# Layer-normed state-space scan block followed by a low-rank-adapted gated feed-forward

A Trainium2 kernel in raw Bass, and a series of changes to it. Each change is traced through the code, then its result is given.

The kernel normalises 1024 tokens, projects them, applies a 4-tap convolution, and runs a state-space scan over 128 heads in 8 groups of 16 heads and 8 chunks of 128 tokens; the gated result is projected into `acc`, and a second normalisation and a feed-forward with low-rank terms follow. Each engine runs its own stream, and semaphores with running counts order the streams. For every chunk the SP queue loads cumulative sums into four quarters of `decay`, GpSimd adds `far` above the causal limit, ScalarE takes `ACT.Exp` with a per-token bias, and VectorE multiplies by `cb`. TensorE then uses the quarters as stationary operands in `inside`, and the SP queue reloads a quarter once `y_psum` counts it. Projections such as `wx_product` use operands split into a high and a low part.

## The inputs

The reference program's inputs, by name, type and shape:

~~~text
L0_attn_input_states: float32 [2, 512, 512]
L0_attn_in_proj_w: float32 [18560, 512]
L0_attn_conv_w: float32 [10240, 1, 4]
L0_attn_conv_b: float32 [10240]
L0_attn_dt_bias: float32 [128]
L0_attn_A_log: float32 [128]
L0_attn_D: float32 [128]
L0_attn_norm_w: float32 [8192]
L0_attn_out_w: float32 [512, 8192]
L0_ffn_w1: float32 [1376, 512]
L0_ffn_w3: float32 [1376, 512]
L0_ffn_w2: float32 [512, 1376]
L0_ffn_lora_A1: float32 [16, 512]
L0_ffn_lora_B1: float32 [1376, 16]
L0_ffn_lora_A3: float32 [16, 512]
L0_ffn_lora_B3: float32 [1376, 16]
L0_ffn_lora_A2: float32 [16, 1376]
L0_ffn_lora_B2: float32 [512, 16]
~~~

## The kernel

This version passes the check below. Parts that the changes do not touch are left out, as marked.

~~~python
from contextlib import ExitStack
import concourse.bass as bass
from concourse import mybir
F32 = mybir.dt.float32
F32R = mybir.dt.float32r
ALU = mybir.AluOpType
ACT = mybir.ActivationFunctionType
P = 128
BATCH, SEQ, HID = 2, 512, 512
TOK = BATCH * SEQ
KT = HID // P
HEADS, HDIM, GROUPS = 128, 64, 8
GH = HEADS // GROUPS
GCH = GH * HDIM
CT = GCH // P
INTER = HEADS * HDIM
CHUNKS = TOK // P
SEQ_CHUNKS = SEQ // P
TILES = CT + 2
HALVES = TILES * BATCH
TAPS = 4
CONV = INTER + 2 * GROUPS * P
FFN = 1376
FT = -(-FFN // P)
FLAST = FFN - (FT - 1) * P
RANK = 16
LORA_SCALE = 32.0 / 16.0
EPS = 1e-5
QUARTERS = 4
QH = GH // QUARTERS
RING = 2
PIECE = KT * P
GATE_PIECES = KT * GCH // PIECE
WPIECES = GATE_PIECES + CT
FRAW = 4
FSPLIT = 8
FHID = 4
FLATE = 3
CB_AT, COPY_AT, SCORES_AT = 8, 11, 13
SILU_LAG = 3
FAR = 1.0e38
EARLY = 2
LN_AT, ECUM_AT, TURN_COLS_AT, COLS_AT, FIRST_GAPS_AT = 1, (5, 7), (8, 10, 12, 14), (9, 11, 13, 15), 14
DT_AT, SCORES_TILE = (1, 2), 8
W_AT = [w for w in range(GATE_PIECES)] + [GATE_PIECES + w * 3 // 2 for w in range(CT)]
STACK = 3 * 2 * RANK
LA_COLS = KT * STACK + 2
NPAR = TILES * TAPS + TILES + CT
CONV_B0 = TILES * TAPS
NORM0 = CONV_B0 + TILES
CUM, DT, ELAST, ECUM = range(4)
def head_u(b):
    return 3 * b + 2
def head_dt(b):
    return 3 * BATCH + (4 + 2 * SEQ_CHUNKS) * b + 3
def head_cum(b):
    return head_dt(b) + 1 + SEQ_CHUNKS
def head_last(b):
    return head_cum(b) + SEQ_CHUNKS
def act_e(b):
    return BATCH + b + 1
def act_sig(b):
    return 2 * BATCH + 1 + b + 1
def act_ln(b):
    return 3 * BATCH + 1 + b + 1
def act_elast(b):
    return 4 * BATCH + 1 + 2 * (b + 1)
ACT_CDEC = act_elast(BATCH - 1) + 1
UP_ORDER = [(0, 0), (1, 0), (0, 1), (1, 1)] + [(m, b) for m in range(2, FT) for b in range(BATCH)]
def up_done(m):
    return UP_ORDER.index((m, BATCH - 1)) + 1
def rows_of(m):
    return P if m < FT - 1 else FLAST
def build(nc, x_in, wx_in, w_in, wdt_in, par_in, dt_bias_in, a_log_in, d_in,
          w1_in, w3_in, w2_in, la_in, lb_in, l2_in, out):
    rows_dram = nc.dram_tensor("cum_scratch", (CHUNKS, HEADS, P), F32, kind="Internal").ap()
    cols_dram = nc.dram_tensor("cols_scratch", (GROUPS, P, 4 * CHUNKS * GH), F32, kind="Internal").ap()
    cdec_dram = nc.dram_tensor("cdec_scratch", (HEADS, CHUNKS), F32, kind="Internal").ap()
    with ExitStack() as ctx:
        def sb(name, shape, dt=F32):
            return ctx.enter_context(nc.sbuf_tensor(name, shape, dt))
        def sem(name):
            return ctx.enter_context(nc.semaphore(name))
        x_h, x_l = sb("x_h", [P, KT, TOK], F32R), sb("x_l", [P, KT, TOK], F32R)
        wg_h, wg_l = sb("wg_h", [P, KT, GCH], F32R), sb("wg_l", [P, KT, GCH], F32R)
        ow_h, ow_l = sb("ow_h", [P, CT, HID], F32R), sb("ow_l", [P, CT, HID], F32R)
        wx_h, wx_l = sb("wx_h", [P, RING, PIECE], F32R), sb("wx_l", [P, RING, PIECE], F32R)
        gT_h, gT_l = sb("gT_h", [P, CT, P], F32R), sb("gT_l", [P, CT, P], F32R)
        raw = sb("raw", [P, 2 * RING, PIECE])
        raw_x, raw_w = raw[:, 0:RING, :], raw[:, RING:2 * RING, :]
        par = sb("par", [P, NPAR])
        acc = sb("acc", [P, CHUNKS, HID])
        ident = sb("ident", [P, P])
        far = sb("far", [P, P])
        minus_half = sb("minus_half", [P, 1])
        one = sb("one", [P, 1])
        cdecT = sb("cdecT", [P, CHUNKS])
        eps = sb("eps", [P, 1])
        stats = sb("stats", [P, CHUNKS, 6])
        moments = sb("moments", [P, CHUNKS, 2])
        inv_std = sb("inv_std", [P, CHUNKS])
        dt_bias = sb("dt_bias", [P, 1])
        a_log = sb("a_log", [P, 1])
        a_pos = sb("a_pos", [P, 1])
        x_ch = sb("x_ch", [P, CT, TOK])
        bcT = sb("bcT", [P, 2, TOK])
        cols = sb("cols", [P, 4, CHUNKS, GH])
        cdec = sb("cdec", [P, GH, CHUNKS])
        d_row = sb("d_row", [P, GH])
        cum0 = sb("cum0", [P, GH])
        decay = sb("decay", [P, GH, P])
        skip = sb("skip", [P, 2, GCH])
        xdt = sb("xdt", [P, 2, GCH])
        xw = sb("xw", [P, GCH])
        b_tok = sb("b_tok", [P, 2, P])
        cb = sb("cb", [P, 2, P])
        sg = sb("sg", [P, GCH])
        y = sb("y", [P, GCH])
# ... lines 119 to 122 left out
        def tok(c):
            return slice(c * P, (c + 1) * P)
        def seq(b):
            return slice(b * SEQ, (b + 1) * SEQ)
# ... lines 127 to 130 left out
        WIDLE = len(w_raw)
        w_raw = w_raw + [raw_w[:, n, :] for n in range(WPIECES - WIDLE)]
        def xn(k, c):
            if k == 0:
                return skip[:, 0, (c % 2) * HID:(c % 2 + 1) * HID].rearrange("p (k t) -> p k t", k=KT)
            return x_ch[:, 0:KT, tok(c)]
        absz = lnp = decay[:, 0:8, :].rearrange("p h t -> p (h t)")
        expz = fix = decay[:, 8:16, :].rearrange("p h t -> p (h t)")
        onep = dA = sg
        sigz = y
# ... lines 141 to 147 left out
        silu1 = sg[:, :].rearrange("p (b n) -> p b n", b=2)
        lora = decay[:, :, :].rearrange("p h t -> p (h t)")
        la_raw, masks = lora[:, 0:KT * STACK], lora[:, KT * STACK:KT * STACK + 2]
        lb_raw = lora[0:STACK, LA_COLS:LA_COLS + FFN]
# ... lines 152 to 157 left out
        bank = [ctx.enter_context(nc.psum_tensor(f"bank{i}", [P, 512], F32)) for i in range(8)]
        proj, xt, yb, cbb, ob = bank[0:2], bank[2:4], bank[4:6], bank[6], bank[7]
        conv_bank = proj + yb
        dt_bank = (cbb, ob)
        low_bank = yb
        def norm_bank(k, c):
            return (xt + yb)[c % 4] if k == 0 else cbb if c < CHUNKS - 1 else yb[1]
        x_loaded = [sem(f"x_loaded{i}") for i in range(CHUNKS)]
        small_loaded = sem("small_loaded")
# ... lines 167 to 169 left out
        cols_loaded = sem("cols_loaded")
        decay_loaded = [sem(f"decay_loaded{q}") for q in range(QUARTERS)]
        rows_stored = sem("rows_stored")
        cdec_stored = sem("cdec_stored")
# ... lines 174 to 180 left out
        const_ready = sem("const_ready")
        pool_step = sem("pool_step")
        stats_ready = sem("stats_ready")
        moments_ready = sem("moments_ready")
# ... lines 185 to 198 left out
        w_l_ready = sem("w_l_ready")
        ow_scaled = sem("ow_scaled")
        proj_ready = sem("proj_ready")
        tap_ready = sem("tap_ready")
        tap_step = sem("tap_step")
        conv_ready = sem("conv_ready")
        x_ready = sem("x_ready")
        xt_ready = sem("xt_ready")
        cb_psum = sem("cb_psum")
        x_copied = sem("x_copied")
        skip_ready = sem("skip_ready")
        xdt_ready = sem("xdt_ready")
        xw_ready = sem("xw_ready")
        b_tok_ready = sem("b_tok_ready")
        cb_ready = sem("cb_ready")
        masked = sem("masked")
        exp_ready = sem("exp_ready")
        score_ready = sem("score_ready")
        y_psum = sem("y_psum")
        z_psum = sem("z_psum")
        st_psum = sem("st_psum")
        gate_psum = sem("gate_psum")
        sg_ready = sem("sg_ready")
        y_sum = sem("y_sum")
        z_ready = sem("z_ready")
        y_total = sem("y_total")
        g_ready = sem("g_ready")
        sq_ready = sem("sq_ready")
        mean_ready = sem("mean_ready")
        rstd_ready = sem("rstd_ready")
        state_decayed = sem("state_decayed")
# ... lines 230 to 259 left out
        def n_state(c):
            return sum(1 for q in range(c) if q % SEQ_CHUNKS < SEQ_CHUNKS - 1)
        def n_inter(c):
            return sum(1 for q in range(c) if q % SEQ_CHUNKS > 0)
        def n_fade(c):
            return sum(1 for q in range(c) if 0 < q % SEQ_CHUNKS < SEQ_CHUNKS - 1)
        NSTATE, NINTER, NFADE = n_state(CHUNKS), n_inter(CHUNKS), n_fade(CHUNKS)
        def half(h):
            return slice(h * 512, (h + 1) * 512)
        def per_head(ap):
            return ap.rearrange("p (h d) -> p h d", h=ap.shape[1] // HDIM)
        def spread(ap, n):
            return ap.unsqueeze(2).broadcast_to([ap.shape[0], ap.shape[1], n])
        def cum_col(c, h):
            return cum0[:, h:h + 1] if c % CHUNKS == 0 else cols[:, CUM, c, h:h + 1]
        def w_part(w, gate_tile, out_tile):
            if w < GATE_PIECES:
                return gate_tile[:, w // 2, half(w % 2)]
            return out_tile[:, w - GATE_PIECES, :]
        def wx_slot(t):
            return (1 + t) % RING
        @block.sync
        def _(sp):
            def load_wx(g, t):
                sp.dma_start(raw_x[:, wx_slot(t), :], wx_in[g, t]).then_inc(wx_loaded[wx_slot(t)], 16)
            def load_w(g, w):
                sp.dma_start(w_raw[w], w_in[g, w]).then_inc(w_loaded[w], 16)
            def load_par(g):
                sp.dma_start(par[:, :], par_in[g]).then_inc(par_loaded, 16)
            def load_cols(g):
                sp.dma_start(cols[:, :, :, :].rearrange("p k c h -> p (k c h)"), cols_dram[g]).then_inc(cols_loaded, 16)
                rows = cdec_dram.rearrange("(g h) c -> g (h c)", g=GROUPS)[g]
                sp.dma_start(cdec[:, :, :].rearrange("p h c -> p (h c)"),
                             rows.unsqueeze(0).broadcast_to([P, GH * CHUNKS])).then_inc(cols_loaded, 16)
                sp.dma_start(d_row[:, :], d_in[g].unsqueeze(0).broadcast_to([P, GH])).then_inc(cols_loaded, 16)
            def load_cum0(g):
                sp.dma_start(cum0[:, :], cols_dram[g, :, 0:GH]).then_inc(cum0_loaded, 16)
            def store_rows(b):
                cs = slice(b * SEQ_CHUNKS, (b + 1) * SEQ_CHUNKS)
                sp.dma_start(rows_dram[cs].rearrange("c h t -> h c t"),
                             ncumT[:, seq(b)].rearrange("p (c t) -> p c t", c=SEQ_CHUNKS)).then_inc(rows_stored, 16)
            def load_decay(g, c, q):
                rows = rows_dram[c].rearrange("(n h) t -> n (h t)", h=QH)[g * QUARTERS + q]
                sp.dma_start(decay[:, q * QH:(q + 1) * QH, :].rearrange("p h t -> p (h t)"),
                             rows.unsqueeze(0).broadcast_to([P, QH * P])).then_inc(decay_loaded[q], 16)
            x_t = x_in.rearrange("(c p) n -> c p n", p=P)
            for c in range(CHUNKS):
# ... lines 307 to 329 left out
            def load_f(p):
                n = KT * rows_of(p // 2)
                src = (w1_in, w3_in)[p % 2][:, (p // 2) * PIECE:(p // 2) * PIECE + n]
                sp.dma_start(raw[:, p % FRAW, 0:n], src).then_inc(f_loaded[p % FRAW], 16)
            def scan(g, following):
                if following is not None:
                    sp.wait_ge(wx_l_ready, g * TILES + TILES + 1)
                    for t in range(RING):
                        load_wx(following, t)
                    sp.wait_ge(w_l_ready, g * WPIECES + WPIECES)
                    for w in range(RING):
                        load_w(following, w)
                    sp.wait_ge(x_ready, g * HALVES + HALVES)
                    load_cum0(following)
                    load_par(following)
                else:
                    sp.wait_ge(wx_l_ready, GROUPS * TILES + 1)
                    sp.wait_ge(w_l_ready, GROUPS * WPIECES)
                    for p in range(FRAW):
                        load_f(p)
                for c in range(CHUNKS):
                    for q in range(QUARTERS):
                        sp.wait_ge(y_psum, (g * CHUNKS + c) * QUARTERS + q + 1)
                        if c + 1 < CHUNKS:
                            load_decay(g, c + 1, q)
                        elif following is not None:
                            load_decay(following, 0, q)
                if following is not None:
                    for w in range(RING, RING + 2):
                        load_w(following, w)
                    sp.wait_ge(g_ready, g * CHUNKS + CHUNKS)
                    for w in range(RING + 2, RING + 8):
                        load_w(following, w)
                    load_cols(following)
                    sp.wait_ge(sq_ready, g * CHUNKS + CHUNKS)
                    for w in range(RING + 8, RING + 10):
                        load_w(following, w)
                    sp.wait_ge(gT_psum, g * (2 * CHUNKS) + 2 * CHUNKS)
                    for w in range(RING + 10, WIDLE):
                        load_w(following, w)
            for t in range(TILES):
                stream(0, t)
                if t == 4:
# ... lines 373 to 379 left out
                    sp.wait_ge(rows_stored, 16 * BATCH)
                    for q in range(QUARTERS):
                        load_decay(0, 0, q)
                if t >= TILES - 4:
# ... lines 384 to 404 left out
            sp.dma_start(skip[0:RANK, 1, :], l2_in[:, HID:HID + GCH]).then_inc(lora2_loaded, 16)
            sp.dma_start(y[0:RANK, 0:FFN - GCH], l2_in[:, HID + GCH:HID + FFN]).then_inc(lora2_loaded, 16)
            for m in range(FT):
                sp.dma_start(w2_raw[m][0:rows_of(m), :], w2_in[0:rows_of(m), m, :]).then_inc(w2_loaded[m], 16)
            for p in range(FRAW, 2 * FT):
                sp.wait_ge(fw_l_ready, p - FRAW + 1)
                load_f(p)
            out_t = out.rearrange("(c p) n -> c p n", p=P)
            for c in range(CHUNKS):
                sp.wait_ge(result_ready, c + 1)
                sp.dma_start(out_t[c], acc[:, c, :]).then_inc(out_stored, 16)
            sp.wait_ge(out_stored, 16 * CHUNKS)
        @block.gpsimd
        def _(pool):
            pool.memset(ident[:, :], 0.0).then_inc(pool_step, 1)
            pool.memset(far[:, :], 0.0).then_inc(pool_step, 1)
            pool.memset(one[:, :], 1.0).then_inc(pool_step, 1)
            pool.memset(minus_half[:, :], -0.5).then_inc(pool_step, 1)
            pool.memset(eps[:, :], EPS).then_inc(pool_step, 1)
            pool.wait_ge(pool_step, 5)
            pool.affine_select(out=ident[:, :], in_=ident[:, :], compare_op=ALU.not_equal, fill=1.0, base=0,
                               pattern=[[-1, P]], channel_multiplier=1).then_inc(const_ready, 1)
            pool.affine_select(out=far[:, :], in_=far[:, :], compare_op=ALU.is_ge, fill=FAR, base=0,
                               pattern=[[1, P]], channel_multiplier=-1).then_inc(const_ready, 1)
            def norm_inverse(k, c):
                n = k * CHUNKS + c
                pool.wait_ge(moments_ready, n + 1)
                pool.tensor_tensor(inv_std[:, c:c + 1], moments[:, c, 1:2], eps[:, :], ALU.add).then_inc(var_ready, 1)
                pool.wait_ge(var_ready, n + 1)
                pool.tensor_tensor(inv_std[:, c:c + 1], inv_std[:, c:c + 1], minus_half[:, :], ALU.pow).then_inc(inv_ready, 1)
            def wx_low(g, t):
                pool.wait_ge(wx_h_ready, g * TILES + t + 2)
                s = wx_slot(t)
                pool.tensor_tensor(wx_l[:, s, :], raw_x[:, s, :], wx_h[:, s, :].bitcast(F32),
                                   ALU.subtract).then_inc(wx_l_ready, 1)
            def w_low(g, w):
                pool.wait_ge(w_h_ready, g * WPIECES + w + 1)
                if w >= GATE_PIECES:
                    n = NORM0 + w - GATE_PIECES
                    pool.tensor_tensor(w_raw[w], w_raw[w], par[:, n:n + 1].broadcast_to([P, PIECE]),
                                       ALU.mult).then_inc(ow_scaled, 1)
                    pool.wait_ge(ow_scaled, g * CT + w - GATE_PIECES + 1)
                dst, src = w_part(w, wg_l, ow_l), w_part(w, wg_h, ow_h)
                pool.tensor_tensor(dst, w_raw[w], src.bitcast(F32), ALU.subtract).then_inc(w_l_ready, 1)
            def skip_of(g, c):
                pool.wait_ge(x_copied, g * CHUNKS + c + 1)
                s = per_head(skip[:, c % 2, :])
                pool.tensor_tensor(s, s, spread(d_row[:, :], HDIM), ALU.mult).then_inc(skip_ready, 1)
            def mask_of(g, c):
                for q in range(QUARTERS):
                    pool.wait_ge(decay_loaded[q], g * (16 * CHUNKS) + 16 * c + 16)
                    d = decay[:, q * QH:(q + 1) * QH, :]
                    pool.tensor_tensor(d, d, far[:, :].unsqueeze(1).broadcast_to([P, QH, P]), ALU.add).then_inc(masked, 1)
            for c in range(CHUNKS):
                norm_inverse(0, c)
                if c == 5:
                    wx_low(0, -1)
            wx_low(0, 0)
            wx_low(0, 1)
            def weights(g, first=False):
                pool.wait_ge(par_loaded, g * 16 + 16)
                for n in range(HALVES):
                    if first and n == 11:
                        mask_of(0, 0)
                    if n % BATCH == 1 and n // BATCH + RING < TILES:
                        wx_low(g, n // BATCH + RING)
                    if n in W_AT:
                        w_low(g, W_AT.index(n))
            def fw_low(p):
                n = KT * rows_of(p // 2)
                pool.wait_ge(fw_h_ready, p + 1)
                pool.tensor_tensor(fw_l[:, p % FSPLIT, 0:n], raw[:, p % FRAW, 0:n], fw_h[:, p % FSPLIT, 0:n].bitcast(F32),
                                   ALU.subtract).then_inc(fw_l_ready, 1)
            def scan(g, last):
                pool.wait_ge(cols_loaded, g * 48 + 48)
                skip_of(g, 0)
                for c in range(CHUNKS):
                    if c + 1 < CHUNKS:
                        skip_of(g, c + 1)
                    if c + 1 < CHUNKS or not last:
                        mask_of(g, c + 1)
                    pool.wait_ge(sq_ready, g * CHUNKS + c + 1)
                    if c >= 2:
                        pool.wait_ge(acc_ready, g * CHUNKS + c - 1)
                    pool.tensor_tensor(mean_sq[:, c % 2:c % 2 + 1], ssq[:, c % 2:c % 2 + 1], eps[:, :],
                                       ALU.add).then_inc(mean_ready, 1)
                    pool.wait_ge(mean_ready, g * CHUNKS + c + 1)
                    pool.tensor_tensor(rstd[:, c % 2:c % 2 + 1], mean_sq[:, c % 2:c % 2 + 1], minus_half[:, :],
                                       ALU.pow).then_inc(rstd_ready, 1)
                    if last and c > 0:
                        norm_inverse(1, c - 1)
                    if last and c == CHUNKS - 2:
                        fw_low(0)
                        fw_low(1)
                    if not last and c >= CHUNKS - RING:
                        wx_low(g, TILES + c - CHUNKS + RING)
            weights(0, True)
            with pool.Fori(0, GROUPS - 1) as g:
                scan(g, False)
                weights(g + 1)
            scan(GROUPS - 1, True)
            pool.wait_ge(la_h_ready, 1)
            pool.tensor_tensor(la_l, la_raw, la_h.bitcast(F32), ALU.subtract).then_inc(la_l_ready, 1)
            fw_low(2)
            fw_low(3)
            norm_inverse(1, CHUNKS - 1)
            pool.wait_ge(inv_ready, 2 * CHUNKS)
            pool.wait_ge(lb_h_ready, FT)
            for m in range(FT):
                mid = slice(2 * RANK, 4 * RANK)
                pool.tensor_tensor(lb[m][mid, :], lb_raw[mid, m * P:m * P + rows_of(m)], lb[m][mid, :].bitcast(F32),
                                   ALU.subtract).then_inc(lb_l_ready, 1)
# ... lines 517 to 525 left out
        def _(act):
            def norm_high(k, c):
                act.wait_ge(xnT_psum, k * CHUNKS + c + 1)
                act.activation(x_h[:, :, tok(c)], norm_bank(k, c)[:, :].rearrange("p (k t) -> p k t", k=KT),
                               ACT.Copy).then_inc(x_h_ready, 1)
# ... lines 531 to 603 left out
            def silu_of(g, n):
                t, b = n // BATCH, n % BATCH
                act.wait_ge(conv_ready, g * HALVES + n + 1)
                dst = bcT[:, t, :] if t < 2 else x_ch[:, t - 2, :]
                act.activation(dst[:, seq(b)], conv[:, n % 4, :], ACT.Silu).then_inc(x_ready, 1)
            def copy_x(g, c):
                if c >= 2:
                    act.wait_ge(y_sum, g * CHUNKS + c - 1)
                act.wait_ge(xdt_ready, g * CHUNKS + c + 1)
                for h in range(2):
                    last = act.activation(skip[:, c % 2, half(h)], xt[h][:, :], ACT.Copy)
                last.then_inc(x_copied, 1)
            def copy_b(g, c):
                act.wait_ge(cb_psum, g * CHUNKS + c + 1)
                act.wait_ge(cb_ready, g * CHUNKS + c + 1)
                act.activation(b_tok[:, c % 2, :], cbb[:, P:2 * P], ACT.Copy).then_inc(b_tok_ready, 1)
            def exp_of(g, c):
                if c == CHUNKS:
                    act.wait_ge(cum0_loaded, g * 16 + 16)
                for q in range(QUARTERS):
                    act.wait_ge(masked, (g * CHUNKS + c) * QUARTERS + q + 1)
                    for h in range(q * QH, (q + 1) * QH):
                        last = act.activation(decay[:, h, :], decay[:, h, :], ACT.Exp, bias=cum_col(c, h), scale=-1.0)
                    last.then_inc(exp_ready, 1)
            def gate_of(g, c):
                if c > 0:
                    act.wait_ge(g_ready, g * CHUNKS + c)
                    act.wait_ge(sq_ready, g * CHUNKS + c)
                act.wait_ge(gate_psum, g * CHUNKS + c + 1)
                for h in range(2):
                    last = act.activation(sg[:, half(h)], proj[h][:, :], ACT.Silu)
                last.then_inc(sg_ready, 1)
            def gT_high(g, c):
                for h in range(2):
                    act.wait_ge(gT_psum, (g * CHUNKS + c) * 2 + h + 1)
                    act.activation(gT_h[:, h * 4:h * 4 + 4, :], yb[h][:, :].rearrange("p (k t) -> p k t", k=4),
                                   ACT.Copy).then_inc(gT_h_ready, 1)
# ... lines 641 to 650 left out
            def convolve(g, beside=None):
                act.wait_ge(par_loaded, g * 16 + 16)
                for n in range(HALVES + SILU_LAG):
                    if n < HALVES:
                        tap_of(g, n)
                    if n >= SILU_LAG:
                        silu_of(g, n - SILU_LAG)
                    if n < HALVES and n % BATCH == 1 and n // BATCH + RING < TILES:
                        wx_high(g, n // BATCH + RING)
                    if n in W_AT:
# ... lines 661 to 670 left out
            def square(g, c):
                act.wait_ge(g_ready, g * CHUNKS + c + 1)
                if c >= 2:
                    act.wait_ge(mean_ready, g * CHUNKS + c - 1)
                act.activation(sg[:, :], y[:, :], ACT.Square, scale=GCH ** -0.5,
                               accum_out=ssq[:, c % 2:c % 2 + 1]).then_inc(sq_ready, 1)
            def scan(g, last):
                for c in range(CHUNKS):
                    if c + 1 < CHUNKS:
                        copy_x(g, c + 1)
                        copy_b(g, c + 1)
                    if c > 0:
                        square(g, c)
                    gT_high(g, c)
                    if last and c > 1:
                        norm_high(1, c - 2)
                    if not last and c >= CHUNKS - RING:
                        wx_high(g, TILES + c - CHUNKS + RING)
                    if c + 1 < CHUNKS or not last:
                        exp_of(g, c + 1)
                    if c == 0:
                        square(g, c)
                    if c + 1 < CHUNKS:
                        gate_of(g, c + 1)
                    if last and c == CHUNKS - 2:
                        fw_high(0)
                        fw_high(1)
            convolve(0, head)
            with act.Fori(0, GROUPS - 1) as g:
                scan(g, False)
                convolve(g + 1)
            scan(GROUPS - 1, True)
            act.wait_ge(lora_loaded, 32)
            act.activation(la_h, la_raw, ACT.Copy).then_inc(la_h_ready, 1)
# ... lines 705 to 728 left out
            def low_high(b):
                act.wait_ge(low_psum, b + 1)
                for k in range(2):
                    act.activation(low[k][:, seq(b)], low_bank[b][0:STACK, :], ACT.Copy,
                                   scale=masks[0:STACK, k:k + 1]).then_inc(low_h_ready, 1)
# ... lines 734 to 758 left out
        def _(dve):
# ... lines 760 to 768 left out
            def norm_apply(k, c):
                n = k * CHUNKS + c
                dve.wait_ge(inv_ready, n + 1)
                if k == 0 and c >= 2:
                    dve.wait_ge(xnT_psum, c - 1)
                dve.tensor_scalar(xn(k, c), acc[:, c, :].rearrange("p (k t) -> p k t", k=KT), moments[:, c, 0:1],
                                  inv_std[:, c:c + 1], ALU.subtract, ALU.mult).then_inc(xn_ready, 1)
            def norm_low(k, c):
                dve.wait_ge(x_h_ready, k * CHUNKS + c + 1)
                dve.tensor_tensor(x_l[:, :, tok(c)], norm_bank(k, c)[:, :].rearrange("p (k t) -> p k t", k=KT),
                                  x_h[:, :, tok(c)].bitcast(F32), ALU.subtract).then_inc(x_l_ready, 1)
# ... lines 780 to 787 left out
            def step(ins):
                done[0] += 1
                ins.then_inc(dve_head, 1)
                return done[0]
            def after(n):
                dve.wait_ge(dve_head, n)
            for b in range(BATCH):
                v = seq(b)
                dve.wait_ge(act_head, act_e(b))
                step(dve.tensor_scalar(dtT[:, v], dt_bank[b][:, :], dt_bias[:, :], 0.0, ALU.add, ALU.max))
                n = step(dve.tensor_scalar(onep[:, v], expz[:, v], 1.0, None, ALU.add))
                assert n == head_u(b)
                after(n)
                step(dve.scalar_tensor_tensor(out=fix[:, v], in0=onep[:, v], scalar=-1.0, in1=expz[:, v],
                                              op0=ALU.add, op1=ALU.subtract))
            def head(t):
                if t in DT_AT:
# ... lines 805 to 808 left out
                    after(3 * (b + 1))
                    after(step(dve.tensor_tensor(fix[:, v], fix[:, v], sigz[:, v], ALU.mult)))
                    after(step(dve.tensor_tensor(fix[:, v], lnp[:, v], fix[:, v], ALU.subtract)))
                    n = step(dve.tensor_tensor(dtT[:, v], dtT[:, v], fix[:, v], ALU.add))
                    assert n == head_dt(b)
                    after(n)
                    after(step(dve.tensor_scalar(dA[:, v], dtT[:, v], a_pos[:, :], None, ALU.mult)))
                    for c in range(b * SEQ_CHUNKS, (b + 1) * SEQ_CHUNKS):
                        n = step(dve.tensor_tensor_scan(ncumT[:, tok(c)], one[:, :].broadcast_to([P, P]), dA[:, tok(c)],
                                                        0.0, ALU.mult, ALU.add))
                    assert n == head_cum(b)
                    after(n)
# ... lines 821 to 824 left out
            def prepare_x(g, c):
                dve.wait_ge(xt_ready, g * CHUNKS + c + 1)
                for h in range(2):
                    last = dve.tensor_tensor(per_head(xdt[:, c % 2, half(h)]), per_head(xt[h][:, :]),
                                             spread(cols[:, DT, c, h * 8:h * 8 + 8], HDIM), ALU.mult)
                last.then_inc(xdt_ready, 1)
            def prepare_xw(g, c):
                if c % SEQ_CHUNKS == SEQ_CHUNKS - 1:
                    return
                dve.wait_ge(xdt_ready, g * CHUNKS + c + 1)
                if n_state(c) > 0:
                    dve.wait_ge(st_psum, g * NSTATE + n_state(c))
                last = dve.tensor_tensor(per_head(xw[:, :]), per_head(xdt[:, c % 2, :]),
                                         spread(cols[:, ELAST, c, :], HDIM), ALU.mult)
                last.then_inc(xw_ready, 1)
            def prepare_cb(g, c):
                dve.wait_ge(cb_psum, g * CHUNKS + c + 1)
                dve.tensor_copy(cb[:, c % 2, :], cbb[:, 0:P]).then_inc(cb_ready, 1)
            def prepare_scores(g, c):
                dve.wait_ge(cb_ready, g * CHUNKS + c + 1)
                for q in range(QUARTERS):
                    dve.wait_ge(exp_ready, (g * CHUNKS + c) * QUARTERS + q + 1)
                    d = decay[:, q * QH:(q + 1) * QH, :]
                    dve.tensor_tensor(d, d, cb[:, c % 2, :].unsqueeze(1).broadcast_to([P, QH, P]),
                                      ALU.mult).then_inc(score_ready, 1)
            def scale_across(g, c):
                if c % SEQ_CHUNKS == 0:
                    return
                dve.wait_ge(z_psum, g * NINTER + n_inter(c) + 1)
                for h in range(2):
                    last = dve.tensor_tensor(per_head(proj[h][:, :]), per_head(proj[h][:, :]),
                                             spread(cols[:, ECUM, c, h * 8:h * 8 + 8], HDIM), ALU.mult)
                last.then_inc(z_ready, 1)
            def combine(g, c):
                dve.wait_ge(skip_ready, g * CHUNKS + c + 1)
                if c > 0:
                    dve.wait_ge(sq_ready, g * CHUNKS + c)
                    dve.wait_ge(gT_psum, (g * CHUNKS + c) * 2)
                for h in range(2):
                    dve.wait_ge(y_psum, (g * CHUNKS + c) * QUARTERS + (h + 1) * (QUARTERS // 2))
                    last = dve.tensor_tensor(y[:, half(h)], yb[h][:, :], skip[:, c % 2, half(h)], ALU.add)
                last.then_inc(y_sum, 1)
                scale_across(g, c)
                fade_state(g, c)
                dve.wait_ge(y_sum, g * CHUNKS + c + 1)
                if c % SEQ_CHUNKS > 0:
                    dve.wait_ge(z_ready, g * NINTER + n_inter(c) + 1)
                    for h in range(2):
                        last = dve.tensor_tensor(y[:, half(h)], y[:, half(h)], proj[h][:, :], ALU.add)
                    last.then_inc(y_total, 1)
                    dve.wait_ge(y_total, g * NINTER + n_inter(c) + 1)
                dve.wait_ge(sg_ready, g * CHUNKS + c + 1)
                dve.tensor_tensor(y[:, :], y[:, :], sg[:, :], ALU.mult).then_inc(g_ready, 1)
            def fade_state(g, c):
                if not 0 < c % SEQ_CHUNKS < SEQ_CHUNKS - 1:
                    return
                dve.wait_ge(z_psum, g * NINTER + n_inter(c) + 1)
                dve.wait_ge(state_ready, g * NSTATE + n_state(c))
                dve.tensor_tensor(per_head(state[:, :]), per_head(state[:, :]), spread(cdec[:, :, c], HDIM),
                                  ALU.mult).then_inc(state_decayed, 1)
            def advance_state(g, c):
                if c % SEQ_CHUNKS == SEQ_CHUNKS - 1:
# ... lines 887 to 891 left out
                for h in range(2):
                    if fade:
                        last = dve.tensor_tensor(state[:, half(h)], state[:, half(h)], xt[h][:, :], ALU.add)
                    else:
                        last = dve.tensor_copy(state[:, half(h)], xt[h][:, :])
                last.then_inc(state_ready, 1)
            def accumulate(g, c):
                dve.wait_ge(o_psum, g * CHUNKS + c + 1)
                dve.wait_ge(rstd_ready, g * CHUNKS + c + 1)
                dve.scalar_tensor_tensor(out=acc[:, c, :], in0=ob[:, :], scalar=rstd[:, c % 2:c % 2 + 1], in1=acc[:, c, :],
                                         op0=ALU.mult, op1=ALU.add).then_inc(acc_ready, 1)
            def gT_low(g, c):
                for h in range(2):
# ... lines 905 to 908 left out
            def convolve(g, scores_tile, beside=None):
                for t in range(TILES):
# ... lines 911 to 913 left out
                    for s, b in order:
# ... lines 915 to 921 left out
                        dve.scalar_tensor_tensor(out=conv[:, n % 4, s:], in0=conv_bank[n % 4][:, 0:SEQ - s], scalar=w,
                                                 in1=conv[:, n % 4, s:], op0=ALU.mult, op1=ALU.add
                                                 ).then_inc(conv_ready if s == TAPS - 1 else tap_step, 1)
                    if t == CB_AT // BATCH:
# ... lines 926 to 934 left out
            def scan(g, last):
                for c in range(CHUNKS):
                    if c + 1 < CHUNKS:
                        prepare_x(g, c + 1)
                        prepare_cb(g, c + 1)
                    combine(g, c)
                    advance_state(g, c)
                    gT_low(g, c)
                    if last and c > 1:
                        norm_low(1, c - 2)
                    if 0 < c < CHUNKS - 1:
                        prepare_xw(g, c + 1)
                    if c > 0:
                        accumulate(g, c - 1)
                        if last:
                            norm_moments(1, c - 1)
                    if c + 1 < CHUNKS:
                        prepare_scores(g, c + 1)
                    if c == 0:
                        prepare_xw(g, c + 1)
                    if last and c > 0:
                        norm_apply(1, c - 1)
                accumulate(g, CHUNKS - 1)
# ... lines 958 to 974 left out
            def merge(m):
# ... lines 976 to 978 left out
                w = w2_raw[m][0:r, :]
                dve.tensor_tensor(w, w, (cbb, ob)[m % 2][0:r, :], ALU.add).then_inc(merged, 1)
            def hid_low(m):
                r = rows_of(m)
                dve.wait_ge(hid_h_ready, m + 1)
                dve.tensor_tensor(hid_l[0:r, m % FHID, :], hidden[m][0:r, :], hid_h[0:r, m % FHID, :].bitcast(F32),
                                  ALU.subtract).then_inc(hid_l_ready, 1)
            for n, (t, b) in enumerate(UP_ORDER):
# ... lines 987 to 990 left out
                dve.tensor_tensor(hidden[t][0:r, seq(b)], xt[n % 2][0:r, :], silu1[0:r, n % 2, :],
                                  ALU.mult).then_inc(hidden_ready, 1)
                if n % BATCH == 0:
                    continue
# ... lines 995 to 999 left out
            for c in range(CHUNKS):
                dve.wait_ge(f_psum, c + 1)
                dve.tensor_tensor(acc[:, c, :], bank[c][:, :], acc[:, c, :], ALU.add).then_inc(result_ready, 1)
        @block.tensor
        def _(pe):
            def split_product(dst, terms, more=False):
                for k, (wh, wl, xh, xl) in enumerate(terms):
                    pe.matmul(dst, wh, xh, start=(k == 0), stop=False)
# ... lines 1008 to 1017 left out
            def wx_product(dst, t, b):
                s = wx_slot(t)
                return split_product(dst, [(wx_h[:, s, tok(q)], wx_l[:, s, tok(q)], x_h[:, q, seq(b)], x_l[:, q, seq(b)])
                                           for q in range(KT)])
# ... lines 1022 to 1066 left out
            def match(g, c):
# ... lines 1068 to 1071 left out
                pe.matmul(cbb[:, 0:P], bcT[:, 0, tok(c)], bcT[:, 1, tok(c)], start=True, stop=True)
                pe.transpose(cbb[:, P:2 * P], bcT[:, 0, tok(c)], ident[:, :]).then_inc(cb_psum, 1)
            def inside(g, c):
                pe.wait_ge(xdt_ready, g * CHUNKS + c + 1)
# ... lines 1076 to 1079 left out
                for h in range(GH):
                    if h % QH == 0:
                        pe.wait_ge(score_ready, (g * CHUNKS + c) * QUARTERS + h // QH + 1)
                    last = pe.matmul(yb[h // 8][:, (h % 8) * HDIM:(h % 8 + 1) * HDIM], decay[:, h, :],
                                     xdt[:, c % 2, h * HDIM:(h + 1) * HDIM], start=True, stop=True)
# ... lines 1085 to 1117 left out
            def project_in(g, n):
# ... lines 1119 to 1123 left out
                wx_product(conv_bank[n % 4][:, :], t, b).then_inc(proj_ready, 1)
            def convolve(g, first, beside=None):
                for n in range(first, HALVES):
                    project_in(g, n)
# ... lines 1128 to 1134 left out
            def scan(g, last):
                for c in range(CHUNKS):
                    if c == 0:
                        inside(g, c)
                    if c + 1 < CHUNKS:
                        turn_x(g, c + 1)
                        if last and c > 2:
                            pe.wait_ge(x_l_ready, CHUNKS + c - 2)
                        match(g, c + 1)
                    if c > 0:
                        inside(g, c)
                        across(g, c)
                    if c == 0:
                        gate(g, 1, (0,))
                    new_state(g, c)
                    if c > 0:
                        project_out(g, c - 1)
                    if last and c > 1:
                        pe.wait_ge(b_tok_ready, g * CHUNKS + min(c + 2, CHUNKS))
                        norm_transpose(1, c - 2)
                    turn_g(g, c)
                    if c + 1 < CHUNKS:
                        gate(g, c + 1, (0, 1) if c > 0 else (1,))
# ... lines 1158 to 1165 left out
            def low_product(b):
                pe.wait_ge(x_l_ready, CHUNKS + SEQ_CHUNKS * (b + 1))
                split_product(low_bank[b][0:STACK, :], [
                    (la_h[:, q * STACK:(q + 1) * STACK], la_l[:, q * STACK:(q + 1) * STACK], x_h[:, q, seq(b)], x_l[:, q, seq(b)])
                    for q in range(KT)]).then_inc(low_psum, 1)
            def second_lora(m):
                if m >= 2:
                    pe.wait_ge(merged, m - 1)
                pe.matmul((cbb, ob)[m % 2][0:rows_of(m), :], a2[m], b2T, start=True, stop=True).then_inc(lora_psum, 1)
            def up(n):
                t, b = UP_ORDER[n]
# ... lines 1177 to 1184 left out
            def up_lora(n):
                t, b = UP_ORDER[n]
                for k, dst in enumerate((proj[n % 2], xt[n % 2])):
                    last = pe.matmul(dst[0:rows_of(t), :], lb[t], low[k][:, seq(b)], start=False, stop=True)
                last.then_inc(h_psum, 1)
# ... lines 1190 to 1236 left out
def kernel(**inputs):
# ... lines 1238 to 1243 left out
    def grouped(rows):
        tail = rows.shape[1:]
        x = rows[:INTER].reshape(GROUPS, CT, P, *tail)
        b = rows[INTER:INTER + GROUPS * P].reshape(GROUPS, 1, P, *tail)
        c = rows[INTER + GROUPS * P:].reshape(GROUPS, 1, P, *tail)
        return np.concatenate([b, c, x], axis=1)
# ... lines 1250 to 1256 left out
    def up_tiles(w):
        full = (FT - 1) * P
        head = w[:full].reshape(FT - 1, P, KT, P).transpose(3, 0, 2, 1).reshape(P, -1)
        tail = w[full:].reshape(FLAST, KT, P).transpose(2, 1, 0).reshape(P, -1)
        return np.concatenate([head, tail], axis=1)
    def down_tiles(w):
        t = np.zeros((FT * P, w.shape[0]), w.dtype)
        t[:FFN] = w.T
        return t.reshape(FT, P, -1).transpose(1, 0, 2)
# ... lines 1266 to 1290 left out
    args = [nc.dram_tensor(k, v.shape, mybir.dt.from_np(v.dtype), kind="ExternalInput").ap() for k, v in arrays.items()]
    args.append(nc.dram_tensor("out", (TOK, HID), F32, kind="ExternalOutput").ap())
# ... lines 1293 to 1296 left out
~~~

## The check

Each version is built for the chip and then run in the instruction-level simulator with its race detector on. The run must end, and the outputs must be finite and agree with the reference within bounds. A version can fail by a data race (a PSUM bank conflict among them), a semaphore race, a deadlock, NaN or inf, wrong values, a read of memory that it has not written, or a refusal by the build. The simulator fills memory that was never written with NaN and refuses most reads of bytes that still belong to an earlier tile.

## Change 1, to the kernel above

~~~diff
--- before.py
+++ after.py
@@ -38,7 +38,7 @@
 FLATE = 3
 CB_AT, COPY_AT, SCORES_AT = 8, 11, 13
 SILU_LAG = 3
-FAR = 1.0e38
+FAR = 3.0e38
 EARLY = 2
 LN_AT, ECUM_AT, TURN_COLS_AT, COLS_AT, FIRST_GAPS_AT = 1, (5, 7), (8, 10, 12, 14), (9, 11, 13, 15), 14
 DT_AT, SCORES_TILE = (1, 2), 8
~~~

The change raises the constant `FAR`, with which `far` is filled and which `mask_of` adds to `decay`, from 1.0e38 to 3.0e38. Two things are to be checked: whether every sum that `mask_of` writes to `decay` stays finite in fp32, and whether the `ACT.Exp` in `exp_of`, with `scale=-1.0` and its `cum_col` bias, gives zero at every masked position.

`far` keeps 0.0 where t - p >= 0 and takes `FAR` elsewhere, so a masked entry of `decay` becomes `FAR` plus one cumulative sum. fp32 ends at 3.4028e38, which leaves 4.0e37 above 3.0e38; the sum is a scan over the 128 tokens of a chunk, whose terms would have to average 3.1e35 to use that up. Adding `FAR` twice would overflow. Each quarter is loaded 64 times, and `mask_of` runs 64 times: once in `weights(0, True)`, eight times in each of seven scans, seven times in the last. Its wait, `g * (16 * CHUNKS) + 16 * c + 16`, names a new load each time, so every sum is finite.

`exp_of` forms -1.0 * `decay` + bias in one fp32 multiply-add. Neighbouring fp32 values near 3.0e38 lie 2.0e31 apart, so a bias of ordinary size leaves -3.0e38. The Trainium skill (ScalarE activation tables) sends arguments past a high threshold to a saturation cubic; exp is below the smallest fp32 subnormal from about -104, so that cubic gives 0, as it does for the -1.0e38 of the kernel above. `prepare_scores` then multiplies 0 by a finite `cb`.

Verdict: it passes the check.

Result: the version passed the check.

## Change 2, to the kernel above

~~~diff
--- before.py
+++ after.py
@@ -498,7 +498,7 @@
                         fw_low(1)
                     if not last and c >= CHUNKS - RING:
                         wx_low(g, TILES + c - CHUNKS + RING)
-            weights(0, True)
+            weights(0)
             with pool.Fori(0, GROUPS - 1) as g:
                 scan(g, False)
                 weights(g + 1)
~~~

The change calls `weights(0)` in place of `weights(0, True)`, so the GpSimd stream no longer issues `mask_of(0, 0)` during the first group's weight preparation. Two things are to be checked: whether each `decay` quarter of group 0, chunk 0 has `far` added before `exp_of` reads it, and whether the increments of `masked` reach every count that `exp_of` awaits.

`mask_of(0, 0)` stood under `if first and n == 11:`, and `first` is now False in `weights(0)`. The remaining call in GpSimd's `scan` is `mask_of(g, c + 1)`, which begins with `mask_of(0, 1)`. The four quarters of group 0, chunk 0 therefore get no `far`.

`masked` now gets 63 calls of 4 increments, 252, while the wait for group 7, chunk 7 reaches (7 * 8 + 7) * 4 + 4 = 256. The stop comes at the start. `exp_of` waits `(g * CHUNKS + c) * QUARTERS + q + 1`, which is 1 for group 0, chunk 0, quarter 0, and `masked` is 0.

The first increment left is in `mask_of(0, 1)`, which needs `decay_loaded[0]` at 32. The first load gives 16; the second stands on the SP queue behind `y_psum` >= 1. `y_psum`, which `combine` awaits at 2 before reading the first bank of `yb`, needs `inside(0, 0)`, whose first matmul waits for `score_ready` >= 1. `prepare_scores(0, 0)` waits for `exp_ready` >= 1, and `exp_of` posts that only after `masked` >= 1. The circle is closed.

Verdict: it deadlocks.

Result: the version deadlocked.

~~~text
DeadlockException: Deadlock detected!
simulate(): machine quiescent with 35 timeline(s) still parked — deadlock:
  core 0 I-126: parked on SemWait { wait: SyncWait { sync_type: semaphore, id: 172, ant_name: Some("cols_out"), wait_mode: sem_ge_imm, wait_value: Some(7), wait_reg: None }, receive_overhead_ns: 0 }
  core 0 I-1635: parked on SemWait { wait: SyncWait { sync_type: semaphore, id: 191, ant_name: Some("masked"), wait_mode: sem_ge_imm, wait_value: Some(1), wait_reg: None }, receive_overhead_ns: 8 }
  core 0 I-1636: parked on DeviceAcquire { device: Engine { engine: Activation, component: WAIT_STAGE }, role: OTHER, parts: DeviceParts { mask: 65535, mode: 0 } }
  core 0 I-1637: parked on DeviceAcquire { device: Engine { engine: Activation, component: WAIT_STAGE }, role: OTHER, parts: DeviceParts { mask: 65535, mode: 0 } }
[cut]
~~~

## Change 3, to the kernel above

~~~diff
--- before.py
+++ after.py
@@ -38,7 +38,6 @@
 FLATE = 3
 CB_AT, COPY_AT, SCORES_AT = 8, 11, 13
 SILU_LAG = 3
-FAR = 1.0e38
 EARLY = 2
 LN_AT, ECUM_AT, TURN_COLS_AT, COLS_AT, FIRST_GAPS_AT = 1, (5, 7), (8, 10, 12, 14), (9, 11, 13, 15), 14
 DT_AT, SCORES_TILE = (1, 2), 8
@@ -91,7 +90,7 @@
         par = sb("par", [P, NPAR])
         acc = sb("acc", [P, CHUNKS, HID])
         ident = sb("ident", [P, P])
-        far = sb("far", [P, P])
+        causal = sb("causal", [P, P])
         minus_half = sb("minus_half", [P, 1])
         one = sb("one", [P, 1])
         cdecT = sb("cdecT", [P, CHUNKS])
@@ -211,7 +210,6 @@
         xw_ready = sem("xw_ready")
         b_tok_ready = sem("b_tok_ready")
         cb_ready = sem("cb_ready")
-        masked = sem("masked")
         exp_ready = sem("exp_ready")
         score_ready = sem("score_ready")
         y_psum = sem("y_psum")
@@ -417,14 +415,14 @@
         @block.gpsimd
         def _(pool):
             pool.memset(ident[:, :], 0.0).then_inc(pool_step, 1)
-            pool.memset(far[:, :], 0.0).then_inc(pool_step, 1)
+            pool.memset(causal[:, :], 1.0).then_inc(pool_step, 1)
             pool.memset(one[:, :], 1.0).then_inc(pool_step, 1)
             pool.memset(minus_half[:, :], -0.5).then_inc(pool_step, 1)
             pool.memset(eps[:, :], EPS).then_inc(pool_step, 1)
             pool.wait_ge(pool_step, 5)
             pool.affine_select(out=ident[:, :], in_=ident[:, :], compare_op=ALU.not_equal, fill=1.0, base=0,
                                pattern=[[-1, P]], channel_multiplier=1).then_inc(const_ready, 1)
-            pool.affine_select(out=far[:, :], in_=far[:, :], compare_op=ALU.is_ge, fill=FAR, base=0,
+            pool.affine_select(out=causal[:, :], in_=causal[:, :], compare_op=ALU.is_ge, fill=0.0, base=0,
                                pattern=[[1, P]], channel_multiplier=-1).then_inc(const_ready, 1)
             def norm_inverse(k, c):
                 n = k * CHUNKS + c
@@ -450,22 +448,15 @@
                 pool.wait_ge(x_copied, g * CHUNKS + c + 1)
                 s = per_head(skip[:, c % 2, :])
                 pool.tensor_tensor(s, s, spread(d_row[:, :], HDIM), ALU.mult).then_inc(skip_ready, 1)
-            def mask_of(g, c):
-                for q in range(QUARTERS):
-                    pool.wait_ge(decay_loaded[q], g * (16 * CHUNKS) + 16 * c + 16)
-                    d = decay[:, q * QH:(q + 1) * QH, :]
-                    pool.tensor_tensor(d, d, far[:, :].unsqueeze(1).broadcast_to([P, QH, P]), ALU.add).then_inc(masked, 1)
             for c in range(CHUNKS):
                 norm_inverse(0, c)
                 if c == 5:
                     wx_low(0, -1)
             wx_low(0, 0)
             wx_low(0, 1)
-            def weights(g, first=False):
+            def weights(g):
                 pool.wait_ge(par_loaded, g * 16 + 16)
                 for n in range(HALVES):
-                    if first and n == 11:
-                        mask_of(0, 0)
                     if n % BATCH == 1 and n // BATCH + RING < TILES:
                         wx_low(g, n // BATCH + RING)
                     if n in W_AT:
@@ -481,8 +472,6 @@
                 for c in range(CHUNKS):
                     if c + 1 < CHUNKS:
                         skip_of(g, c + 1)
-                    if c + 1 < CHUNKS or not last:
-                        mask_of(g, c + 1)
                     pool.wait_ge(sq_ready, g * CHUNKS + c + 1)
                     if c >= 2:
                         pool.wait_ge(acc_ready, g * CHUNKS + c - 1)
@@ -498,7 +487,7 @@
                         fw_low(1)
                     if not last and c >= CHUNKS - RING:
                         wx_low(g, TILES + c - CHUNKS + RING)
-            weights(0, True)
+            weights(0)
             with pool.Fori(0, GROUPS - 1) as g:
                 scan(g, False)
                 weights(g + 1)
@@ -621,7 +610,7 @@
                 if c == CHUNKS:
                     act.wait_ge(cum0_loaded, g * 16 + 16)
                 for q in range(QUARTERS):
-                    act.wait_ge(masked, (g * CHUNKS + c) * QUARTERS + q + 1)
+                    act.wait_ge(decay_loaded[q], g * (16 * CHUNKS) + 16 * c + 16)
                     for h in range(q * QH, (q + 1) * QH):
                         last = act.activation(decay[:, h, :], decay[:, h, :], ACT.Exp, bias=cum_col(c, h), scale=-1.0)
                     last.then_inc(exp_ready, 1)
@@ -839,14 +828,14 @@
                 last.then_inc(xw_ready, 1)
             def prepare_cb(g, c):
                 dve.wait_ge(cb_psum, g * CHUNKS + c + 1)
-                dve.tensor_copy(cb[:, c % 2, :], cbb[:, 0:P]).then_inc(cb_ready, 1)
+                dve.tensor_tensor(cb[:, c % 2, :], cbb[:, 0:P], causal[:, :], ALU.mult).then_inc(cb_ready, 1)
             def prepare_scores(g, c):
                 dve.wait_ge(cb_ready, g * CHUNKS + c + 1)
                 for q in range(QUARTERS):
                     dve.wait_ge(exp_ready, (g * CHUNKS + c) * QUARTERS + q + 1)
                     d = decay[:, q * QH:(q + 1) * QH, :]
-                    dve.tensor_tensor(d, d, cb[:, c % 2, :].unsqueeze(1).broadcast_to([P, QH, P]),
-                                      ALU.mult).then_inc(score_ready, 1)
+                    dve.scalar_tensor_tensor(out=d, in0=d, scalar=1.0, in1=cb[:, c % 2, :].unsqueeze(1).broadcast_to([P, QH, P]),
+                                             op0=ALU.min, op1=ALU.mult).then_inc(score_ready, 1)
             def scale_across(g, c):
                 if c % SEQ_CHUNKS == 0:
                     return
~~~

The change drops `far`, `mask_of` and `masked`, multiplies `cb` by a 0/1 `causal` tile, and clamps `decay` with `ALU.min` in `prepare_scores`. Two things are to be checked: whether every score outside the causal triangle is exactly zero whatever `ACT.Exp` returns there, and whether `exp_of`, waiting on `decay_loaded`, is ordered after the loads of both `decay` and the `cols` bias.

`causal` is 1.0 where t - p >= 0 and 0.0 elsewhere, and `prepare_cb` multiplies it into `cb`. In `prepare_scores`, `op0=ALU.min` against 1.0 comes before the product, so +inf becomes 1 and 1 * 0 is 0. The scores outside the triangle are zero.

`exp_of` waits for `decay_loaded[q]` at 16 per load, so `decay` has landed. For chunk c >= 1 that load stands behind `y_psum` of the previous chunk, hence behind `inside` and `xdt_ready`, which `prepare_x` posts after reading the same group's `cols`. A later group's chunk 0 waits for `cum0_loaded`. Both places hold.

What `ACT.Exp` writes decides. Its argument is the cumulative sum at token p minus that at token t. Below the diagonal, t < p, this is a positive sum of up to 127 softplus steps times `a_pos`. fp32 exp overflows above 88.72, and steps averaging 0.70 reach 88.9. With `far` gone, `exp_of` writes inf in that corner of `decay`, before the clamp reads it. The clamp would keep the scores right; the check's rule against inf is what breaks.

Verdict: it produces NaN or inf.

Result: the version produced NaN or inf.

~~~text
NonfiniteError: dt.float32@decay_set:[[2048, 128], [1, 128]]_acted has 2300 nonfinite elements, 14.0380859375%
~~~
